# A change to a kernel

A Trainium2 kernel in Tile for eight cores. Each change is traced through the code before it is run; then its result is given, and at the end why.

## The inputs

From the reference program:

~~~python
kernel_name = 'mk_sandwich_d1_jaxref_r8_17b569'
_drawn_inputs = setup_float32
def setup_float32(seed: int=0):
    np.random.seed(seed)
    _w = jnp.asarray
    def _L0_attn_setup():
        import jax, jax.numpy as jnp
        import numpy as np
        K_FACTOR = 0.5
        key = jax.random.key(0)
        k1, k2, k3, k4 = jax.random.split(key, 4)
        B, S, H, I = (1, 256, 512, 1376)
        x = jax.random.normal(k1, (B, S, H), dtype=jnp.float32)
        w_gate = jax.random.normal(k2, (I, H), dtype=jnp.float32) * 0.02
        w_up = jax.random.normal(k3, (I, H), dtype=jnp.float32) * 0.02
        w_down = jax.random.normal(k4, (H, I), dtype=jnp.float32) * 0.02
        return {'x': x, 'w_gate': w_gate, 'w_up': w_up, 'w_down': w_down}
    _L0_attn_in = _L0_attn_setup()
    def _L0_ffn_setup():
        import jax, jax.numpy as jnp
        import numpy as np
        BLOCK = 128
        def weight_dequant(w, scale, block=BLOCK):
            O, I = w.shape
            wb = w.reshape(O // block, block, I // block, block)
            return (wb * scale[:, None, :, None]).reshape(O, I)
        key = jax.random.key(0)
        k1, k2, k3 = jax.random.split(key, 3)
        B, S, D_IN, D_OUT = (4, 256, 512, 512)
        x = jax.random.normal(k1, (B, S, D_IN), dtype=jnp.float32)
        weight = jax.random.normal(k2, (D_OUT, D_IN), dtype=jnp.float32)
        weight_scale = jax.random.uniform(k3, (D_OUT // BLOCK, D_IN // BLOCK), dtype=jnp.float32, minval=0.5, maxval=1.5)
        return {'x': x, 'weight': weight, 'weight_scale': weight_scale}
    _L0_ffn_in = _L0_ffn_setup()
    _d = {'L0_attn_x': _L0_attn_in['x'], 'L0_attn_w_gate': _L0_attn_in['w_gate'], 'L0_attn_w_up': _L0_attn_in['w_up'], 'L0_attn_w_down': _L0_attn_in['w_down'], 'L0_ffn_weight': _L0_ffn_in['weight'], 'L0_ffn_weight_scale': _L0_ffn_in['weight_scale']}
    _x0 = _d['L0_attn_x']
    _d['L0_attn_x'] = jax.random.normal(jax.random.fold_in(jax.random.key(0), 1), (1, 2048, 512), dtype=_x0.dtype)
    del _x0
    return _d
def setup_float32(seed=0):
    import zlib
    import numpy as np
    out = dict(_drawn_inputs(seed))
    spreads = {}
    factors = {}
    for name, (base, spread) in spreads.items():
        noise = np.random.default_rng([zlib.crc32(name.encode()), seed]).standard_normal(out[name].shape)
        drawn = base * np.exp(spread * noise) if base else spread * noise
        out[name] = jnp.asarray(drawn.astype(out[name].dtype))
    for name, factor in factors.items():
        out[name] = (out[name] * factor).astype(out[name].dtype)
    return out
def setup_inputs():
    return {k: jnp.asarray(v).astype(jnp.bfloat16) for k, v in setup_float32(0).items()}
~~~

## The kernel

This version passes the check below. Lines that stand in the diff are not repeated here, as marked.

~~~python
from concourse import mybir
import concourse.bass as bass
from concourse.libnrt import PhysicalAddress, logical_to_physical_core_id, get_dma_mask_from_physical
from concourse.masks import make_identity
F32 = mybir.dt.float32
BF16 = mybir.dt.bfloat16
F16 = mybir.dt.float16
I32 = mybir.dt.int32
ACT = mybir.ActivationFunctionType
OP = mybir.AluOpType
ENG = mybir.EngineType
AX = mybir.AxisListType
H = 512
I = 1376
KEEP = 688
EPS = 1e-5
NIT = 10
# ... lines 18 to 50 stand in the diff
            (nc.sync, nc.scalar)[t].dma_start(out=xt[:], in_=x[0, t * 128:(t + 1) * 128, :])
            xs.append(xt)
        warm = sb([128, 512], BF16, "warm")
# ... lines 54 to 59 stand in the diff
        for k in range(NIT):
            nc.vector.memset(pw[:, k:k + 1], -(2.0 ** (k - 1)))
        wgT = sb([128, 4, I], BF16, "wgT")
        wuT = sb([128, 4, I], BF16, "wuT")
        wdT = sb([128, 11, H], BF16, "wdT")
        wfT = sb([128, 4, H], BF16, "wfT")
        for c0, cn in CH:
            nc.sync.dma_start_transpose(out=wgT[:, :, c0:c0 + cn], in_=wg[c0:c0 + cn, :])
        for c0, cn in CH:
            nc.sync.dma_start_transpose(out=wuT[:, :, c0:c0 + cn], in_=wu[c0:c0 + cn, :])
        nc.sync.dma_start_transpose(out=wdT[:, 0:10, :], in_=wd[:, 0:1280])
        nc.sync.dma_start_transpose(out=wdT[:, 10:11, :], in_=wd[:, 1248:1376])
        nc.sync.dma_start_transpose(out=wfT[:, :, :], in_=wf[:, :])
        ident = sb([128, 128], BF16, "ident")
        make_identity(nc, ident[:])
        ident16 = sb([128, 128], F16, "ident16")
        nc.gpsimd.tensor_copy(ident16[:], ident[:])
        sc = sb([128, 4, 4], BF16, "sc")
        nc.gpsimd.dma_start(out=sc[:], in_=wsc[:, :].unsqueeze(0).to_broadcast([128, 4, 4]))
        nc.gpsimd.memset(wdT[0:32, 10, :], 0.0)
        wfS = sb([128, 4, 4, 128], BF16, "wfS")
        for o in range(4):
            for i in range(4):
                nc.gpsimd.tensor_scalar(
                    out=wfS[:, i, o, :], in0=wfT[:, i, o * 128:(o + 1) * 128],
                    scalar1=sc[:, o, i:i + 1], scalar2=1.0, op0=OP.mult, op1=OP.mult)
        every = []
        for t in range(2):
# ... lines 88 to 147 stand in the diff
        def abs_dve(t, c0, cn):
            nc.vector.tensor_scalar(out=ab[t][:, c0:c0 + cn].bitcast(I32), in0=s[t][:, c0:c0 + cn].bitcast(I32),
                                    scalar1=0x7fffffff, scalar2=None, op0=OP.bitwise_and)
# ... lines 151 to 350 stand in the diff
                recv = cc.sems[t]
                for arm in tc.SwitchCoreId([ENG.Pool, ENG.SP]):
                    rank = arm.logical % 8
                    first = arm.logical - rank
                    dst = logical_to_physical_core_id(first, arm.node_id_4)
                    masks = [get_dma_mask_from_physical(logical_to_physical_core_id(first + r, arm.node_id_4), dst)
                             for r in range(8)]
                    if rank:
                        pa = PhysicalAddress.from_phys(dst, node_id=arm.node_id_4)
                        cc.remote_dma(every[t][:, rank, :], ys[t][:], remote_sem=recv, pid=pa.pnc,
                                      routing_id=pa.rid, dma_engine_mask=masks[rank])
                    else:
                        nc.sync.dma_start(out=ov[t][:, 0, :], in_=ys[t][:])
                        if t == 0:
                            cc.wait_entry_barrier(synchronizes=[])
                        cc.wait_inc(recv, sum(masks[r].bit_count() for r in range(1, 8)), acquire=[every[t][:]])
                        nc.sync.dma_start(out=ov[t][:, 1:8, :], in_=every[t][:, 1:8, :])
~~~

## The check

Each version is built for the chip and then run in the instruction-level simulator with its race detector on. The run must end, and the outputs must be finite and agree with the reference within bounds. A version can fail by a data race, a semaphore race, a deadlock, NaN or inf, wrong values, a read of memory that it has not written, or a refusal by the build. The simulator fills memory that was never written with NaN and refuses most reads of bytes that still belong to an earlier tile. Tile gives a tile its slot at its first write; tiles of one tag take their slots in the order in which the code first writes them, while other ready work may be reordered; a deadlock over slots is found when the kernel is built.

## Change 1, to the kernel above

~~~diff
--- before.py
+++ after.py
@@ -18,33 +18,105 @@
 CH = [(0, 512), (512, 512), (1024, 352)]
 FW = 128
 UW = 344
+COL = 0.00051
 def input_shard_spec():
     return {"L0_attn_x": (None, ("core_a", "core_b", "hbm"), None)}
+class Plan:
+    HOP = {"pe": 0.21, "dve": 0.13, "act": 0.15, "pool": 0.15, "dma": 0.0}
+    def __init__(self):
+        self.ops = []
+        self.writer, self.readers = {}, {}
+    def add(self, eng, dur, reads, writes, fn, *args, bias=0.0, not_before=0.0):
+        i = len(self.ops)
+        raw, order = set(), set()
+        for r in reads:
+            if r in self.writer:
+                raw.add(self.writer[r])
+        for w in writes:
+            if w in self.writer:
+                order.add(self.writer[w])
+            order.update(self.readers.get(w, ()))
+        for r in reads:
+            self.readers.setdefault(r, set()).add(i)
+        for w in writes:
+            self.writer[w] = i
+            self.readers[w] = set()
+        order.discard(i)
+        self.ops.append(dict(eng=eng, dur=dur, raw=raw, order=order - raw, fn=fn, args=args, bias=bias, nb=not_before))
+        return i
+    def schedule(self):
+        n = len(self.ops)
+        users = [[] for _ in range(n)]
+        for i, o in enumerate(self.ops):
+            for d in o["raw"] | o["order"]:
+                users[d].append(i)
+        tail = [0.0] * n
+        for i in range(n - 1, -1, -1):
+            o = self.ops[i]
+            tail[i] = o["dur"] + o["bias"] + max(
+                [tail[u] + (self.HOP[o["eng"]] if i in self.ops[u]["raw"] else 0.05) for u in users[i]], default=0.0)
+        start = [None] * n
+        free = {}
+        todo = set(range(n))
+        while todo:
+            best = None
+            for i in todo:
+                o = self.ops[i]
+                deps = o["raw"] | o["order"]
+                if any(start[d] is None for d in deps):
+                    continue
+                r = max([o["nb"], free.get(o["eng"], 0.0)] + [
+                    start[d] + self.ops[d]["dur"] + (self.HOP[self.ops[d]["eng"]] if (d in o["raw"] or self.ops[d]["eng"] != o["eng"]) else 0.0)
+                    for d in deps])
+                c = (r, -tail[i], i)
+                if best is None or c < best:
+                    best = c
+            r, _, i = best
+            start[i] = r
+            free[self.ops[i]["eng"]] = r + self.ops[i]["dur"]
+            todo.remove(i)
+        return start
+    def emit(self, filler):
+        start = self.schedule()
+        order = sorted(range(len(self.ops)), key=lambda i: (start[i], i))
+        pe_end = None
+        for i in order:
+            o = self.ops[i]
+            if o["eng"] == "pe":
+                if pe_end is not None and start[i] - pe_end > 0.4:
+                    filler(int((start[i] - pe_end - 0.12) / 0.263))
+                pe_end = start[i] + o["dur"]
+            o["fn"](*o["args"])
+        self.start = start
 def kernel(tc, ins, outs):
     nc = tc.nc
     x = ins["L0_attn_x"]
     wg, wu, wd = ins["L0_attn_w_gate"], ins["L0_attn_w_up"], ins["L0_attn_w_down"]
     wf, wsc = ins["L0_ffn_weight"], ins["L0_ffn_weight_scale"]
     out = outs[0]
-    ops = []
-    def at(time, fn, *args):
-        ops.append((time, len(ops), fn, args))
+    plan = Plan()
+    add = plan.add
     with (
         tc.sbuf_pool(name="c", bufs=1) as cp,
-        tc.psum_pool(name="pm", bufs=4) as pm,
-        tc.psum_pool(name="pt", bufs=2) as pt,
-        tc.psum_pool(name="pf", bufs=1) as pf,
+        tc.psum_pool(name="pp", bufs=1) as pp,
     ):
         names = iter(range(100000))
         def sb(shape, dtype=F32, nm="v"):
             tl = cp.tile(shape, dtype, name=f"{nm}{next(names)}")
             return tl
-        def psum(width=512):
-            tl = pm.tile([128, width], F32, name="mm")
-            return tl
-        def tpsum(dtype):
-            tl = pt.tile([128, 4, 128], dtype, name="ptr")
-            return tl
+        mm = []
+        for j in range(4):
+            bank = pp.tile([128, 512], F32, name=f"mm{j}")
+            mm.append(bank)
+        tb = []
+        for j in range(2):
+            bank = pp.tile([128, 512], F32, name=f"tb{j}")
+            tb.append(bank)
+        fold = pp.tile([128, 512], F32, name="fold")
+        tb.append(fold)
+        wps = pp.tile([128, 512], F32, name="wps")
+        def tview(j, dtype):
+            return tb[j][:].bitcast(dtype)[:, 0:512].rearrange("p (k c) -> p k c", k=4)
         xs = []
         for t in range(2):
             xt = sb([128, H], BF16, "x")
@@ -54,6 +126,8 @@
         nc.vector.memset(warm[:], 0.0)
         eps = sb([128, 1])
         nc.vector.memset(eps[:], EPS)
+        half0 = sb([128, 1])
+        nc.vector.memset(half0[:], 0.5)
         scr = sb([128, 1])
         nc.scalar.activation(out=scr[:], in_=warm[:, 0:1], func=ACT.Sqrt)
         pw = sb([128, NIT])
@@ -88,60 +162,53 @@
             ev = sb([128, 8, H], BF16, "every")
             nc.gpsimd.memset(ev[:, 0, 0:8], 0.0)
             every.append(ev)
-        wps = pf.tile([128, 512], F32, name="wps")
-        def filler(n, src=None):
+        def filler(n):
             for _ in range(n):
-                nc.tensor.matmul(wps[:], warm[:, 0:128], warm[:] if src is None else src, start=True, stop=True)
-        at(9.0, filler, 9)
-        def ln_stats(t0, srcs, res, hop=0.2):
-            st = sb([128, 6 * len(srcs())] if callable(srcs) else [128, 6 * len(srcs)])
-            res["mv"] = sb([128, 2])
-            res["sd"] = sb([128, 1])
-            res["rs"] = sb([128, 1])
-            return st
-        def bn(st, j, src):
-            nc.vector.bn_stats(out=st[:, 6 * j:6 * j + 6], in_=src())
-        def aggr(st, n, mv):
-            nc.vector.bn_aggr(out=mv[:], in_=st[:, 0:6 * n].rearrange("p (n s) -> p n s", s=6) if n > 1 else st[:, 0:6])
-        def sqrt(mv, sd):
-            nc.scalar.activation(out=sd[:], in_=mv[:, 1:2], func=ACT.Sqrt, bias=eps[:], scale=1.0)
-        def recip(sd, rs):
-            nc.vector.reciprocal(out=rs[:], in_=sd[:])
-        def norm(dst, src, mv, rs):
-            nc.vector.tensor_scalar(out=dst[:], in0=src[:], scalar1=mv[:, 0:1], scalar2=rs[:],
-                                    op0=OP.subtract, op1=OP.mult)
-        def tr4(src, cell):
-            cell["p"] = tpsum(F16)
-            for k in range(4):
-                nc.tensor.transpose(cell["p"][:, k, :], src[:, k * 128:(k + 1) * 128], ident16[:])
-        def evac(dst, cell, eng):
-            (nc.scalar.copy if eng == "act" else nc.vector.tensor_copy)(dst, cell["p"][:])
+                nc.tensor.matmul(wps[:], warm[:, 0:128], warm[:], start=True, stop=True)
+        def ln_stats(tag, srcs, durs):
+            n = len(srcs)
+            st, mv, sd, rs = sb([128, 6 * n]), sb([128, 2]), sb([128, 1]), sb([128, 1])
+            for j, (toks, ap) in enumerate(srcs):
+                add("dve", durs, toks, [f"{tag}.st{j}"], lambda j=j, ap=ap: nc.vector.bn_stats(
+                    out=st[:, 6 * j:6 * j + 6], in_=ap))
+            sin = st[:].rearrange("p (n s) -> p n s", s=6) if n > 1 else st[:]
+            add("dve", 0.08, [f"{tag}.st{j}" for j in range(n)], [f"{tag}.mv"],
+                lambda: nc.vector.bn_aggr(out=mv[:], in_=sin))
+            add("act", 0.19, [f"{tag}.mv"], [f"{tag}.sd"], lambda: nc.scalar.activation(
+                out=sd[:], in_=mv[:, 1:2], func=ACT.Sqrt, bias=eps[:], scale=1.0))
+            add("dve", 0.075, [f"{tag}.sd"], [f"{tag}.rs"], lambda: nc.vector.reciprocal(out=rs[:], in_=sd[:]))
+            return mv, rs
+        def norm(eng, dur, src, stoks, tag, mv, rs, dst, dtok):
+            add("dve", dur, stoks + [f"{tag}.rs"], [dtok], lambda: nc.vector.tensor_scalar(
+                out=dst[:], in0=src[:], scalar1=mv[:, 0:1], scalar2=rs[:], op0=OP.subtract, op1=OP.mult))
+        def transpose4(src, stok, bank, dst, dtok, eng):
+            def tr():
+                for k in range(4):
+                    nc.tensor.transpose(tview(bank, F16)[:, k, :], src[:, k * 128:(k + 1) * 128], ident16[:])
+            add("pe", 0.27, [stok], [f"tb{bank}"], tr)
+            add(eng, 0.478 if eng == "act" else 0.331, [f"tb{bank}"], [dtok],
+                lambda: (nc.scalar.copy if eng == "act" else nc.vector.tensor_copy)(dst[:], tview(bank, F16)))
         xnT = [sb([128, 4, 128], F16, "xnT") for _ in range(2)]
-        tx = [dict(bn=11.0, ag=11.7, sq=11.9, rc=12.45, nm=12.6, tr=13.1, ev=13.4),
-              dict(bn=11.8, ag=12.95, sq=13.1, rc=13.75, nm=13.9, tr=14.85, ev=15.1)]
+        add("dma", 0.0, [], ["x0"], lambda: None, not_before=11.02)
+        add("dma", 0.0, [], ["x1"], lambda: None, not_before=11.3)
+        for ci, tm in enumerate((12.9, 14.95, 16.45)):
+            add("dma", 0.0, [], [f"wg{ci}"], lambda: None, not_before=tm)
+        for ci, tm in enumerate((18.5, 20.6, 22.1)):
+            add("dma", 0.0, [], [f"wu{ci}"], lambda: None, not_before=tm)
         for t in range(2):
-            st, mv, sd, rs, cell = sb([128, 6]), sb([128, 2]), sb([128, 1]), sb([128, 1]), {}
+            mv, rs = ln_stats(f"nx{t}", [([f"x{t}"], xs[t][:])], 0.602)
             xn = sb([128, H], F16, "xn")
-            q = tx[t]
-            at(q["bn"], bn, st, 0, lambda t=t: xs[t][:])
-            at(q["ag"], aggr, st, 1, mv)
-            at(q["sq"], sqrt, mv, sd)
-            at(q["rc"], recip, sd, rs)
-            at(q["nm"], norm, xn, xs[t], mv, rs)
-            at(q["tr"], tr4, xn, cell)
-            at(q["ev"], evac, xnT[t][:], cell, "dve")
-            if t == 1:
-                at(13.3, lambda sd=sd: nc.scalar.activation(out=scr[:], in_=sd[:], func=ACT.Silu))
+            norm("dve", 0.323, xs[t], [f"x{t}"], f"nx{t}", mv, rs, xn, f"xn{t}")
+            transpose4(xn, f"xn{t}", t, xnT[t], f"xnT{t}", "dve")
+        add("act", 1.38, ["nx0.sd", "nx1.sd"], ["table"], lambda: nc.scalar.activation(
+            out=scr[:], in_=eps[:], func=ACT.Silu))
         s = [sb([128, I], F32, "s") for _ in range(2)]
         ab = [sb([128, I], F32, "ab") for _ in range(2)]
         ms = [sb([128, 4], F32, "ms") for _ in range(2)]
-        def mm4(cell, t, w, c0, cn):
-            cell["ps"] = psum()
+        def mm4(bank, t, w, c0, cn):
             for k in range(4):
-                nc.tensor.matmul(cell["ps"][:, :cn], xnT[t][:, k, :], w[:, k, c0:c0 + cn],
+                nc.tensor.matmul(mm[bank][:, :cn], xnT[t][:, k, :], w[:, k, c0:c0 + cn],
                                  start=(k == 0), stop=(k == 3))
-        def silu(t, cell, c0, cn):
-            nc.scalar.activation(out=s[t][:, c0:c0 + cn], in_=cell["ps"][:, :cn], func=ACT.Silu)
         def abs_act(t, ci, c0, cn):
             nc.scalar.activation(out=ab[t][:, c0:c0 + cn], in_=s[t][:, c0:c0 + cn], func=ACT.Abs,
                                  accum_out=ms[t][:, ci:ci + 1])
@@ -151,200 +218,166 @@
         def sum_dve(t, ci, c0, cn):
             nc.vector.tensor_reduce(out=ms[t][:, ci:ci + 1], in_=s[t][:, c0:c0 + cn], axis=AX.X, op=OP.add,
                                     apply_absolute_value=True)
-        tg = [[13.9, 15.0, 17.0], [16.0, 17.6, 18.6]]
-        for t in range(2):
-            for ci, (c0, cn) in enumerate(CH):
-                cell, q = {}, tg[t][ci]
-                at(q, mm4, cell, t, wgT, c0, cn)
-                at(q + 1.0, silu, t, cell, c0, cn)
-                if t == 0:
-                    at(q + 1.6, sum_dve, t, ci, c0, cn)
-                    at(q + 1.9, abs_dve, t, c0, cn)
-                else:
-                    at(q + 1.05, abs_act, t, ci, c0, cn)
-        rr = [None, None]
+        for bank, (t, ci) in enumerate([(0, 0), (0, 1), (1, 0), (0, 2), (1, 1), (1, 2)]):
+            c0, cn = CH[ci]
+            bank %= 4
+            add("pe", 4 * cn * 0.00044, [f"xnT{t}", f"wg{ci}"], [f"mm{bank}"], mm4, bank, t, wgT, c0, cn,
+                bias=3.0 if t == 0 else 0.0)
+            add("act", 0.05 + cn * 0.00083, [f"mm{bank}", "table"], [f"s{t}.{ci}"],
+                lambda t=t, c0=c0, cn=cn, bank=bank: nc.scalar.activation(
+                    out=s[t][:, c0:c0 + cn], in_=mm[bank][:, :cn], func=ACT.Silu))
+            if t == 0:
+                add("dve", 0.08 + cn * 0.00102, [f"s{t}.{ci}"], [f"ms{t}.{ci}"], sum_dve, t, ci, c0, cn)
+                add("dve", 0.07 + cn * 0.00052, [f"s{t}.{ci}"], [f"ab{t}.{ci}"], abs_dve, t, c0, cn)
+            else:
+                add("act", 0.19 + cn * 0.00083, [f"s{t}.{ci}"], [f"ab{t}.{ci}", f"ms{t}.{ci}"], abs_act, t, ci, c0, cn)
+        rr, mean = [], []
         for t in range(2):
             m0, m1, m, r = (sb([128, 1]) for _ in range(4))
-            rr[t] = r
-            def part(t=t, m0=m0, m1=m1):
-                nc.vector.tensor_scalar(out=m0[:], in0=ms[t][:, 0:1], scalar1=ms[t][:, 1:2], scalar2=1.0 / I,
-                                        op0=OP.add, op1=OP.mult)
-                nc.vector.tensor_scalar(out=m1[:], in0=m0[:], scalar1=1e-30, scalar2=None, op0=OP.add)
-            def total(t=t, m1=m1, m=m):
-                nc.vector.scalar_tensor_tensor(out=m[:], in0=ms[t][:, 2:3], scalar=1.0 / I, in1=m1[:],
-                                               op0=OP.mult, op1=OP.add)
-            at((17.9, 19.95)[t], part)
-            at((18.7, 20.3)[t], total)
-            at((18.95, 20.5)[t], recip, m, r)
+            rr.append(r)
+            mean.append(m)
+            add("dve", 0.13, [f"ms{t}.0", f"ms{t}.1"], [f"m0{t}"], lambda t=t, m0=m0: nc.vector.tensor_scalar(
+                out=m0[:], in0=ms[t][:, 0:1], scalar1=ms[t][:, 1:2], scalar2=1.0 / I, op0=OP.add, op1=OP.mult))
+            add("dve", 0.07, [f"m0{t}"], [f"m1{t}"], lambda m0=m0, m1=m1: nc.vector.tensor_scalar(
+                out=m1[:], in0=m0[:], scalar1=1e-30, scalar2=None, op0=OP.add))
+            add("dve", 0.07, [f"m1{t}", f"ms{t}.2"], [f"m{t}"], lambda t=t, m1=m1, m=m: nc.vector.scalar_tensor_tensor(
+                out=m[:], in0=ms[t][:, 2:3], scalar=1.0 / I, in1=m1[:], op0=OP.mult, op1=OP.add))
+            add("dve", 0.075, [f"m{t}"], [f"r{t}"], lambda m=m, r=r: nc.vector.reciprocal(out=r[:], in_=m[:]))
+        SPLIT = [(0, 640), (640, 736)]
+        keyA = sb([128, I], F16, "keyA")
+        for h, (c0, cn) in enumerate(SPLIT):
+            add("dve", 0.13 + cn * 0.00052, ["r0", "ab0.0", "ab0.1", "ab0.2"], [f"keyA{h}"],
+                lambda c0=c0, cn=cn: nc.vector.tensor_scalar(
+                    out=keyA[:, c0:c0 + cn], in0=ab[0][:, c0:c0 + cn], scalar1=rr[0][:], scalar2=None, op0=OP.mult))
         sclB = sb([128, NIT])
-        at(20.6, lambda: nc.vector.tensor_scalar(out=sclB[:], in0=pw[:], scalar1=rr[1][:], scalar2=None, op0=OP.mult))
-        keyA = sb([128, I], F16, "keyA")
-        at(19.05, lambda: nc.vector.tensor_scalar(out=keyA[:], in0=ab[0][:], scalar1=rr[0][:], scalar2=None,
-                                                  op0=OP.mult))
+        add("dve", 0.134, ["r1"], ["sclB"], lambda: nc.vector.tensor_scalar(
+            out=sclB[:], in0=pw[:], scalar1=rr[1][:], scalar2=None, op0=OP.mult))
         maskA = sb([128, I], F16, "maskA")
         signB = sb([128, I], BF16, "signB")
-        half0 = sb([128, 1])
-        nc.vector.memset(half0[:], 0.5)
         rho = [half0, half0]
-        base = [None, None]
-        cnt = [None, None]
-        SPLIT = [(0, 640), (640, 736)]
-        fold = {}
-        def cmpA(k, h):
+        def cmpA(k, h, th):
             c0, cn = SPLIT[h]
             nc.vector.tensor_scalar(out=maskA[:, c0:c0 + cn], in0=keyA[:, c0:c0 + cn], scalar1=2.0 ** (k - 1),
-                                    scalar2=0.5 if k == 0 else rho[0][:], op0=OP.mult, op1=OP.is_lt)
+                                    scalar2=0.5 if k == 0 else th[:], op0=OP.mult, op1=OP.is_lt)
         def foldA(k, h):
-            if h == 0:
-                fold["p"] = pf.tile([128, FW], F32, name="fold")
             for j in range(*((0, 5) if h == 0 else (5, 11))):
                 n = min(FW, I - j * FW)
-                nc.tensor.matmul(fold["p"][:, :n], ident16[:], maskA[:, j * FW:j * FW + n],
+                nc.tensor.matmul(fold[:, :n], ident16[:], maskA[:, j * FW:j * FW + n],
                                  start=(j == 0), stop=(j == 10))
-        def baseop(t):
-            base[t] = sb([128, 1])
-            nc.vector.tensor_scalar(out=base[t][:], in0=rho[t][:], scalar1=2.0, scalar2=-0.5, op0=OP.mult, op1=OP.add)
-        def countA(k):
-            cnt[0] = sb([128, 1])
-            jk = sb([128, FW], F16)
-            nc.vector.tensor_scalar(out=jk[:], in0=fold["p"][:], scalar1=0.0, scalar2=None,
-                                    op0=OP.add, op1=OP.add, accum_out=cnt[0][:])
-        def update(t):
-            nr = sb([128, 1])
-            nc.vector.scalar_tensor_tensor(out=nr[:], in0=cnt[t][:], scalar=(KEEP + 0.5, 0.5)[t], in1=base[t][:],
-                                           op0=OP.is_lt, op1=OP.add)
+        def step(t, k, cnt):
+            base, nr, th = sb([128, 1]), sb([128, 1]), rho[t]
+            add("dve", 0.07, [f"rho{t}"], [f"base{t}"], lambda: nc.vector.tensor_scalar(
+                out=base[:], in0=th[:], scalar1=2.0, scalar2=-0.5, op0=OP.mult, op1=OP.add))
+            add("dve", 0.07, [f"cnt{t}", f"base{t}"], [f"rho{t}"], lambda: nc.vector.scalar_tensor_tensor(
+                out=nr[:], in0=cnt[:], scalar=(KEEP + 0.5, 0.5)[t], in1=base[:], op0=OP.is_lt, op1=OP.add))
             rho[t] = nr
-        def signs(k):
-            cnt[1] = sb([128, 1])
-            nc.scalar.activation(out=signB[:], in_=ab[1][:], func=ACT.Sign, scale=sclB[:, k:k + 1],
-                                 bias=rho[1][:], accum_out=cnt[1][:])
-        P = 1.74
-        A0, B0 = 19.95, 20.8
+        prod = [sb([128, I], BF16, "prod") for _ in range(2)]
+        def up(j):
+            t, q = j % 2, j // 2
+            c0, bank = q * UW, 2 + j % 2
+            need = [f"wu{ci}" for ci, (a, n) in enumerate(CH) if a < c0 + UW and c0 < a + n]
+            add("pe", 4 * UW * COL, [f"xnT{t}"] + need, [f"mm{bank}"], mm4, bank, t, wuT, c0, UW, bias=-8.0)
+            add("dve", 0.427, [f"mm{bank}"] + [f"s{t}.{ci}" for ci in range(3)], [f"p{t}.{q}"],
+                lambda: nc.vector.tensor_mul(prod[t][:, c0:c0 + UW], s[t][:, c0:c0 + UW], mm[bank][:, :UW]), bias=-8.0)
         for k in range(NIT):
-            a = A0 + k * P
-            at(a, cmpA, k, 0)
-            at(a + 0.31, cmpA, k, 1)
-            at(a + 0.46, foldA, k, 0)
-            at(a + 0.62, baseop, 0)
-            at(a + 0.77, foldA, k, 1)
-            at(a + 1.27, countA, k)
-            at(a + 1.55, update, 0)
-            b = B0 + k * P
-            at(b, signs, k)
-            at(b + 0.05, baseop, 1)
-            at(A0 + (k + 1) * P + 0.69, update, 1)
-        prod = [sb([128, I], BF16, "prod") for _ in range(2)]
-        def times_s(t, cell, c0, cn):
-            nc.vector.tensor_mul(prod[t][:, c0:c0 + cn], s[t][:, c0:c0 + cn], cell["ps"][:, :cn])
-        for j in range(8):
-            t, c0 = j % 2, (j // 2) * UW
-            cell = {}
-            at(A0 + j * P + 1.08, mm4, cell, t, wuT, c0, UW)
-            at(A0 + (j + 1) * P + 0.70, times_s, t, cell, c0, UW)
-        at(37.9, lambda: nc.scalar.activation(out=scr[:], in_=eps[:], func=ACT.Sqrt))
+            cA, cB, jk = sb([128, 1]), sb([128, 1]), sb([128, FW], F16)
+            tA, tB = rho
+            for h in range(2):
+                cn = SPLIT[h][1]
+                add("dve", (0.07 if k == 0 else 0.13) + cn * 0.00026, [f"keyA{h}", "rho0"], [f"maskA{h}"], cmpA, k, h, tA)
+                add("pe", cn * COL, [f"maskA{h}"], ["fold"], foldA, k, h)
+            add("dve", 0.198, ["fold"], ["cnt0"], lambda cA=cA, jk=jk: nc.vector.tensor_scalar(
+                out=jk[:], in0=fold[:, :FW], scalar1=0.0, scalar2=None, op0=OP.add, op1=OP.add, accum_out=cA[:]))
+            step(0, k, cA)
+            add("act", 1.52, ["sclB", "rho1"] + [f"ab1.{ci}" for ci in range(3)], ["cnt1", "sign"],
+                lambda k=k, cB=cB, tB=tB: nc.scalar.activation(
+                    out=signB[:], in_=ab[1][:], func=ACT.Sign, scale=sclB[:, k:k + 1], bias=tB[:], accum_out=cB[:]))
+            step(1, k, cB)
+            if k < 8:
+                up(k)
+        add("act", 1.38, ["cnt1"], ["table"], lambda: nc.scalar.activation(out=scr[:], in_=eps[:], func=ACT.Sqrt))
         ys = [sb([128, H], BF16, "y") for _ in range(2)]
-        def post(t, b, ev1, ev2, lasteng):
+        def post(t, heng, heval, banks, tbanks):
             hb = sb([128, I], BF16, "hb")
             hT = sb([128, 11, 128], BF16, "hT")
             T = sb([128, 1])
             key = keyA if t == 0 else ab[1]
-            def thr():
-                if t == 0:
-                    nc.vector.tensor_scalar(out=T[:], in0=rho[0][:], scalar1=2.0 ** (1 - NIT), scalar2=None, op0=OP.mult)
-                else:
-                    nc.vector.scalar_tensor_tensor(out=T[:], in0=rho[1][:], scalar=2.0 ** (1 - NIT), in1=mB[:],
-                                                   op0=OP.mult, op1=OP.mult)
-            def hmul(g):
-                c0, cn = CH[g]
-                nc.vector.scalar_tensor_tensor(out=hb[:, c0:c0 + cn], in0=key[:, c0:c0 + cn], scalar=T[:],
-                                               in1=prod[t][:, c0:c0 + cn], op0=OP.is_ge, op1=OP.mult)
-            def htr(g, cell):
-                cell["p"] = tpsum(BF16)
+            ktok = ["keyA0", "keyA1"] if t == 0 else [f"ab1.{ci}" for ci in range(3)]
+            th = rho[t]
+            if t == 0:
+                add("dve", 0.07, ["rho0"], ["T0"], lambda: nc.vector.tensor_scalar(
+                    out=T[:], in0=th[:], scalar1=2.0 ** (1 - NIT), scalar2=None, op0=OP.mult))
+            else:
+                add("dve", 0.07, ["rho1", "m1"], ["T1"], lambda: nc.vector.scalar_tensor_tensor(
+                    out=T[:], in0=th[:], scalar=2.0 ** (1 - NIT), in1=mean[1][:], op0=OP.mult, op1=OP.mult))
+            def hmul(eng, c0, cn):
+                eng.scalar_tensor_tensor(out=hb[:, c0:c0 + cn], in0=key[:, c0:c0 + cn], scalar=T[:],
+                                         in1=prod[t][:, c0:c0 + cn], op0=OP.is_ge, op1=OP.mult)
+            def htr(g, bank):
                 for j in range(min(4, 11 - 4 * g)):
                     blk = 4 * g + j
                     lo = blk * 128 if blk < 10 else 1248
-                    nc.tensor.transpose(cell["p"][:, j, :], hb[:, lo:lo + 128], ident[:])
-            def hev(g, cell, eng):
+                    nc.tensor.transpose(tview(bank, BF16)[:, j, :], hb[:, lo:lo + 128], ident[:])
+            def down(ks, hh):
+                for k in ks:
+                    nc.tensor.matmul(mm[banks[hh]][:, :256], hT[:, k, :], wdT[:, k, hh * 256:(hh + 1) * 256],
+                                     start=(k == 0), stop=(k == 10))
+            for g, (c0, cn) in enumerate(CH):
+                pool = heng[g] == "pool"
+                add(heng[g], 0.06 + cn * (0.00205 if pool else 0.00118), [f"T{t}"] + ktok + [f"p{t}.{q}" for q in range(4)],
+                    [f"h{t}.{g}"], hmul, nc.gpsimd if pool else nc.vector, c0, cn)
+            for g in range(3):
                 n = min(4, 11 - 4 * g)
-                (nc.scalar.copy if eng == "act" else nc.vector.tensor_copy)(
-                    hT[:, 4 * g:4 * g + n, :], cell["p"][:, :n, :])
-            at(b, thr)
-            tb = [b + 0.2, b + 0.86, b + 1.85]
-            te = [b + 1.52, b + 2.35, b + 2.95]
-            cells = [{}, {}, {}]
-            pd = {}
-            def down(ks, hs):
-                for k in ks:
-                    for hh in hs:
-                        if (hh not in pd):
-                            pd[hh] = psum(256)
-                        nc.tensor.matmul(pd[hh][:], hT[:, k, :], wdT[:, k, hh * 256:(hh + 1) * 256],
-                                         start=(k == 0), stop=(k == 10))
+                bank = tbanks[g]
+                add("pe", n * 0.067, [f"h{t}.{g}"] + ([f"h{t}.1"] if g == 2 else []), [f"tb{bank}" if bank < 2 else "fold"], htr, g, bank)
+                act = heval[g] == "act"
+                add(heval[g], 0.05 + n * 0.107 if act else 0.08 + n * 0.063, [f"tb{bank}" if bank < 2 else "fold"], [f"hT{t}.{g}"],
+                    lambda g=g, n=n, bank=bank, act=act: (nc.scalar.copy if act else nc.vector.tensor_copy)(
+                        hT[:, 4 * g:4 * g + n, :], tview(bank, BF16)[:, :n, :]))
             for g in range(3):
-                at(tb[g], hmul, g)
-                at(tb[g] + 0.75, htr, g, cells[g])
-                at(te[g], hev, g, cells[g], ev1)
-            at(te[0] + 0.45, down, range(0, 4), (0, 1))
-            at(te[1] + 0.45, down, range(4, 8), (0, 1))
-            at(te[2] + 0.45, down, range(8, 11), (0,))
-            at(te[2] + 0.46, down, range(8, 11), (1,))
-            d = te[2] + 1.25
-            at(te[1] + 0.46, filler, 1, hb[:, 0:512])
-            def stats(t0, srcs):
-                st, mv, sd, rs = sb([128, 12]), sb([128, 2]), sb([128, 1]), sb([128, 1])
-                for j, fn in enumerate(srcs):
-                    at(t0 + 0.34 * j, bn, st, j, fn)
-                at(t0 + 0.80, aggr, st, 2, mv)
-                at(t0 + 1.0, sqrt, mv, sd)
-                at(t0 + 1.32, recip, sd, rs)
-                return mv, rs
-            mv, rs = stats(d, [lambda: pd[0][:], lambda: pd[1][:]])
+                for hh in range(2):
+                    ks = range(4 * g, min(11, 4 * g + 4))
+                    add("pe", len(ks) * 256 * COL, [f"hT{t}.{g}"], [f"mm{banks[hh]}"], down, ks, hh)
+            mv, rs = ln_stats(f"nd{t}", [([f"mm{banks[hh]}"], mm[banks[hh]][:, :256]) for hh in range(2)], 0.333)
             x1 = sb([128, H], F32, "x1")
             def resid(hh):
-                nc.vector.scalar_tensor_tensor(out=x1[:, hh * 256:(hh + 1) * 256], in0=pd[hh][:], scalar=rs[:],
-                                               in1=xs[t][:, hh * 256:(hh + 1) * 256], op0=OP.mult, op1=OP.add)
-            e = d + 1.55
-            at(e, resid, 0)
-            at(e + 0.39, resid, 1)
+                sl = slice(hh * 256, (hh + 1) * 256)
+                nc.vector.scalar_tensor_tensor(out=x1[:, sl], in0=mm[banks[hh]][:, :256], scalar=rs[:],
+                                               in1=xs[t][:, sl], op0=OP.mult, op1=OP.add)
+            for hh in range(2):
+                add("dve", 0.396, [f"mm{banks[hh]}", f"nd{t}.rs"], [f"x1{t}.{hh}"], resid, hh)
             nm = sb([128, 1])
-            at(e + 0.40, lambda: nc.vector.scalar_tensor_tensor(out=nm[:], in0=mv[:, 0:1], scalar=-1.0, in1=rs[:],
-                                                               op0=OP.mult, op1=OP.mult))
-            mv2, rs2 = stats(e + 0.85, [lambda: x1[:, 0:256], lambda: x1[:, 256:512]])
+            add("dve", 0.07, [f"nd{t}.rs"], [f"nm{t}"], lambda: nc.vector.scalar_tensor_tensor(
+                out=nm[:], in0=mv[:, 0:1], scalar=-1.0, in1=rs[:], op0=OP.mult, op1=OP.mult))
+            mv2, rs2 = ln_stats(f"ne{t}", [([f"x1{t}.{hh}"], x1[:, hh * 256:(hh + 1) * 256]) for hh in range(2)], 0.335)
             xn = sb([128, H], F16, "xn")
-            f = e + 0.85 + 1.55
-            at(f, norm, xn, x1, mv2, rs2)
-            cell = {}
-            at(f + 0.2, filler, 2, hb[:, 0:512])
-            at(f + 0.6, tr4, xn, cell)
+            norm("dve", 0.456, x1, [f"x1{t}.0", f"x1{t}.1"], f"ne{t}", mv2, rs2, xn, f"xm{t}")
             x1T = sb([128, 4, 128], F16, "x1T")
-            at(f + 1.0, evac, x1T[:], cell, ev2)
-            pq = {}
+            transpose4(xn, f"xm{t}", t, x1T, f"x1T{t}", "act")
             def ffn(hh):
-                pq[hh] = psum(256)
                 for k in range(4):
-                    nc.tensor.matmul(pq[hh][:], x1T[:, k, :], wfS[:, k, 2 * hh:2 * hh + 2, :],
+                    nc.tensor.matmul(mm[banks[hh]][:, :256], x1T[:, k, :], wfS[:, k, 2 * hh:2 * hh + 2, :],
                                      start=(k == 0), stop=(k == 3))
-            at(f + 1.45, ffn, 0)
-            at(f + 1.46, ffn, 1)
-            g = f + 2.2
-            mv3, rs3 = stats(g, [lambda: pq[0][:], lambda: pq[1][:]])
+            for hh in range(2):
+                add("pe", 4 * 256 * COL, [f"x1T{t}"], [f"mm{banks[hh]}"], ffn, hh)
+            mv3, rs3 = ln_stats(f"nf{t}", [([f"mm{banks[hh]}"], mm[banks[hh]][:, :256]) for hh in range(2)], 0.333)
             cc = sb([128, 1])
-            at(g + 1.55, lambda: nc.vector.scalar_tensor_tensor(out=cc[:], in0=mv3[:, 0:1], scalar=rs3[:], in1=nm[:],
-                                                               op0=OP.mult, op1=OP.subtract))
+            add("dve", 0.13, [f"nf{t}.rs", f"nm{t}"], [f"cc{t}"], lambda: nc.vector.scalar_tensor_tensor(
+                out=cc[:], in0=mv3[:, 0:1], scalar=rs3[:], in1=nm[:], op0=OP.mult, op1=OP.subtract))
             z = sb([128, H], F32, "z")
             def zmul(hh):
-                nc.vector.scalar_tensor_tensor(out=z[:, hh * 256:(hh + 1) * 256], in0=pq[hh][:], scalar=rs3[:],
-                                               in1=x1[:, hh * 256:(hh + 1) * 256], op0=OP.mult, op1=OP.add)
-            at(g + 1.65, zmul, 0)
-            at(g + 2.05, zmul, 1)
-            at(g + 2.6, lambda: nc.vector.tensor_scalar(out=ys[t][:], in0=z[:], scalar1=cc[:], scalar2=None,
-                                                        op0=OP.subtract))
-        mB = m
-        post(0, A0 + NIT * P, "dve", "dve", "dve")
-        post(1, A0 + NIT * P + 2.4, "act", "act", "dve")
+                sl = slice(hh * 256, (hh + 1) * 256)
+                nc.vector.scalar_tensor_tensor(out=z[:, sl], in0=mm[banks[hh]][:, :256], scalar=rs3[:],
+                                               in1=x1[:, sl], op0=OP.mult, op1=OP.add)
+            for hh in range(2):
+                add("dve", 0.396, [f"mm{banks[hh]}", f"nf{t}.rs", f"x1{t}.{hh}"], [f"z{t}.{hh}"], zmul, hh)
+            add("dve", 0.396, [f"z{t}.0", f"z{t}.1", f"cc{t}"], [f"y{t}"], lambda: nc.vector.tensor_scalar(
+                out=ys[t][:], in0=z[:], scalar1=cc[:], scalar2=None, op0=OP.subtract))
+        post(0, ("dve", "dve", "dve"), ("act", "act", "act"), (0, 1), (0, 1, 0))
+        post(1, ("pool", "pool", "dve"), ("act", "act", "act"), (2, 3), (2, 1, 2))
+        filler(9)
         with tc.manual_schedule(engines={ENG.PE, ENG.Activation, ENG.DVE}):
-            for _, _, fn, args in sorted(ops, key=lambda o: o[:2]):
-                fn(*args)
+            plan.emit(filler)
         ov = out[0, :, :].rearrange("(r t p) f -> t p r f", p=128, t=2)
         with tc.collective(replica_groups=[list(range(8))], shared_outs=[every[0][:], every[1][:]], sems=2) as cc:
             for t in range(2):
~~~

### Trace

1. The diff, in order.
   - Constant `COL` and class `Plan` are added: tokens, a list scheduler and `emit`.
   - The three PSUM pools become one pool `pp`, `bufs=1`, with tiles `mm0..3`, `tb0`, `tb1`, `fold` and `wps`. `tview` makes 16-bit views of `tb[j]`.
   - `half0` is memset earlier.
   - `filler` loses its `src`, and `filler(9)` is called before the manual schedule.
   - Every timed `at(...)` becomes an `add(...)` with read and write tokens: norms, transposes, gate, means, search, up, post.
   - `post(1)` puts two `hmul` calls on `nc.gpsimd`.
   - Emission becomes `plan.emit(filler)`. The collective tail is unchanged.

2. PSUM space. The eight tiles are [128, 512] F32, 2048 bytes each, one bank: 4 + 2 + 1 + 1 = 8 banks, and the Trainium skill gives eight per partition. Do the loop tiles share a tag through the variable `bank`? They carry distinct names, just as `sb` makes many tiles in a `bufs=1` pool from one variable `tl`, with only `name=f"{nm}{next(names)}"` to separate them. Eight slots fit exactly, nothing rotates, and no slot wait remains.

3. Does `emit` respect its edges? `start[i]` is at least `start[d] + dur` for each dependency, and an op is passed over while `any(start[d] is None ...)`. Equal starts, possible behind the zero-length "dma" ops, sort by `i`, and each edge points to a smaller `i`. Negative biases alter only `tail`, which is a tie-break. Emission is therefore a topological order; Tile then derives hardware waits from actual accesses in that order. What remains is whether the tokens cover the real data.

4. Token collisions. `f"m{t}"` gives m0 and m1; `f"m0{t}"` gives m00 and m01; `f"m1{t}"` gives m10 and m11. `T1` reads "m1", which is `mean[1]`, as intended. `f"x{t}"` gives x1, while residuals are "x10.0" through "x11.1". No token names two things.

5. First layer. `ln_stats` chains st0, mv, sd, rs; `norm` needs rs, which implies mv. `transpose4` writes "tb0" or "tb1" and the copy reads it. `tview` takes 512 F32, bitcasts to 1024 F16, keeps 512 and splits them 4 by 128. Transposes are F16 with `ident16`, or BF16 with `ident`, so the output dtype matches the input. Runs are 128 contiguous elements on 4-byte boundaries, so each pair fills one word.

6. Gate loop. Trips use banks 0, 1, 2, 3, 0, 1. Trip 4, (1,1), writes mm0, whose writer and silu reader were added at trip 0, so it follows both. The silu lambda binds `bank=bank` and `c0=c0`, and `mm4` receives its arguments by value. Late binding does not occur here. All three `ms` columns are written before the means: `m0` needs columns 0 and 1, `m` needs column 2.

7. Search. Trip k=0: `tA, tB = rho` is `half0` twice, memset before. `cmpA` 0 and 1 write mask columns 0–640 and 640–1376. `foldA` half 0 runs j=0..4 (640 columns) and half 1 runs j=5..10, the last with 96. Both write "fold", so half 1 follows half 0; start is at j=0 and stop at j=10. The count reads 128 columns. At k=5, half 0 of the fold waits for the k=4 count through `readers`. `step` captures `th` before `rho[t] = nr`, so each base uses the right generation. At k=9 the last `nr` is what `post` takes as `th`. For B, sign k binds `tB=tB`, and `update` waits for "cnt1" and "base1".

8. Up projection. j=0..7 alternates banks 2 and 3; four quarters of 344 make 1376. For q=1, columns 344–688 touch chunks 0 and 1, and `need` lists both. The multiplication reads all of s for that t. j=2 writes mm2 after the j=0 product read it, so the bank is covered.

9. Post, PSUM. Do the two posts overlap in a bank? `post(0)` uses mm0/1 and tb0, tb1, tb0, then tb0; `post(1)` uses mm2/3 and fold, tb1, fold, then tb1. Bank 2's token is written "fold" for both writer and reader, so the first `htr` of B comes after the last count of A. Down groups are chained on `mm{bank}`: k=0 starts, 10 stops, each half in its own bank. `ffn` writes the same bank only after `resid` and `bn_stats` read it.

10. Post, data. `hmul` needs T, the key, and all four product quarters. Block 10 starts at column 1248, inside chunk 2, and the zeroed first 32 rows of `wdT[.., 10, ..]` remain. `hT` has 4 + 4 + 3 = 11 blocks, all copied before `down` reads them. `nm` reads `mv` after rs; `cc` and `zmul` have their tokens.

11. The Pool instruction. Its operands are `ab[1]` F32, `T` [128,1], `prod` BF16 and output `hb` BF16, all in SBUF, so the skill's ban on GpSimd touching PSUM is respected. The Trainium skill does not say whether the engine takes this three-operand form with `is_ge`; nothing shown refuses it. Pool is outside the manual engines. Its earlier work waits only for weights, and the switch needs `ys`, so even if `hmul` for B fell behind the t=0 switch, that switch needs `ys[0]`, the entry barrier from the peers and, in the arm of rank 0, the arrivals of their `ys[0]`. No cycle forms.

12. Remaining places. `filler` writes `wps`, which nobody reads, from the memset `warm`. APs made before a first write, such as `st[:]`, resemble the old `xnT[t][:]` handed to `at`. Arithmetic and constants match the old formulas, so the values should hold.

13. Forecast. No token is found missing. The riskiest new access is B's transpose into the shared `fold` bank; `[f"tb{bank}" if bank < 2 else "fold"]` closes it. The residual doubt is a build refusal of the GpSimd `scalar_tensor_tensor`, or of the width-changing bitcast. A pass is expected.

Verdict before the run: it passes the check (chance of passing: 77 in 100).

### Result

The version was refused by the build.

~~~text
ValueError: I-673: Engine Pool is invalid for TensorScalarPtr instruction. Must be DVE. A scalar_tensor_tensor runs only on the Vector engine (DVE), and the compiler refuses the program. Use nc.vector.scalar_tensor_tensor
~~~

## Trying a fix

The message (I-673) says that a `scalar_tensor_tensor`, built as a TensorScalarPtr instruction, was placed on Engine Pool and runs only on DVE. Step 11 of the trace left this form open and step 13 named its refusal as a doubt. `post(1, ("pool", "pool", "dve"), ...)` makes `heng[0]` and `heng[1]` "pool", so `hmul` receives `nc.gpsimd` for chunks 0 and 1 and calls `eng.scalar_tensor_tensor`. The old `hmul` always used `nc.vector`. `post(0)` and chunk 2 of `post(1)` name "dve", and every other printed `scalar_tensor_tensor` is on `nc.vector`, so no second place has the slip. The repair is to put those two calls on the Vector engine. Changing the tuple does so and also gives the planner the right queue and duration, whereas changing only the `hmul` argument would leave a false Pool entry in the schedule.

~~~diff
--- before.py
+++ after.py
@@ -375,5 +375,5 @@
                 out=ys[t][:], in0=z[:], scalar1=cc[:], scalar2=None, op0=OP.subtract))
         post(0, ("dve", "dve", "dve"), ("act", "act", "act"), (0, 1), (0, 1, 0))
-        post(1, ("pool", "pool", "dve"), ("act", "act", "act"), (2, 3), (2, 1, 2))
+        post(1, ("dve", "dve", "dve"), ("act", "act", "act"), (2, 3), (2, 1, 2))
         filler(9)
         with tc.manual_schedule(engines={ENG.PE, ENG.Activation, ENG.DVE}):
~~~

All six `hmul` calls now use `nc.vector`, the engine that the message requires, with unchanged operands and arithmetic. Tokens stay the same, so the new order is still topological, and no tile is added: PSUM stays at eight banks. The remaining risk is a fault that the early refusal hid, such as the bitcast views of the PSUM banks, a slot conflict or an uncovered access. The token review found none, so a pass is likely. Chance of passing: 85 in 100.

The patched version passed the check.

The run confirms that the build accepts the kernel once both calls are on the Vector engine and that nothing else fails the check; the patched version was not run on a chip. The patch cures the fault. It gives up the change's sharing of these multiplications with Pool. The `nc.gpsimd if pool else nc.vector` choice remains, unused, and would bring the refusal back if a `heng` entry named "pool" again.

## Why change 1 failed

The rule comes from the build: a `scalar_tensor_tensor` runs only on the Vector engine. Operand placement plays no part, since `ab[1]`, `T`, `prod` and `hb` are all in SBUF. Before the change, `hmul` had no engine argument and issued on `nc.vector` directly, so no timing entry could move it to another engine.

On a chip. The build refuses this version, so no program exists and nothing reaches a chip.

The trace in hindsight. Step 11 reached the right call and closed it wrongly. It checked that no operand lies in PSUM and went on with "nothing shown refuses it". The absence of a refusal was taken as permission, and step 13 left the very refusal as "residual doubt".

The printed code gave warning. The kernel's visible Pool compute is `memset`, `tensor_copy` and `tensor_scalar`; before the change every printed `scalar_tensor_tensor` was on `nc.vector`. The change moved an operation to an engine where no passing line used it. The printed code does not state the rule itself, and knowing it decides the case.

Step 7 also says `update` waits for "cnt1" and "base1", but no function of that name remains; the op inside `step` has those reads. Step 10's "all copied before `down` reads them" holds group by group: each group waits only for its own `hT{t}.{g}`, which suffices. Step 8's "reads all of s for that t" is true of the tokens only: the `tensor_mul` itself reads the 344 columns of its quarter. Step 1's "Every timed `at(...)` becomes an `add(...)`" leaves out the `at` lines that issued `filler`: the first became the plain call `filler(9)`, and the two in `post` were dropped.

To carry over. When a change moves an operation to another engine through a parameter, expand the call for each argument value and check that the engine accepts that instruction, not only that it can reach the operands. A `scalar_tensor_tensor` must stay on the Vector engine.
